# A change to a kernel

A Trainium2 kernel in raw Bass. Each change is traced through the code before it is run; then its result is given, and at the end why.

## The inputs

The reference program's inputs, by name, type and shape:

~~~text
L0_attn_a_x: float32 [4, 1024, 128]
L0_attn_a_w_wave: float32 [128, 24]
L0_attn_a_b_wave: float32 [24]
L0_attn_a_w_query: float32 [128, 128]
L0_attn_a_b_query: float32 [128]
L0_attn_a_key_weight: float32 [16]
L0_attn_a_w_se1: float32 [128, 32]
L0_attn_a_b_se1: float32 [32]
L0_attn_a_w_se2: float32 [32, 128]
L0_attn_a_b_se2: float32 [128]
L0_attn_a_w_out: float32 [128, 128]
L0_attn_b_W_in: float32 [128, 512]
L0_attn_b_W_A: float32 [256, 16]
L0_attn_b_W_B: float32 [256, 16]
L0_attn_b_W_C: float32 [256, 16]
L0_attn_b_W_out: float32 [256, 128]
L0_attn_b_norm_w: float32 [256]
L0_ffn_ln1_g: float32 [128]
L0_ffn_ln1_b: float32 [128]
L0_ffn_w_qkv: float32 [128, 384]
L0_ffn_b_qkv: float32 [384]
L0_ffn_w_o: float32 [128, 128]
L0_ffn_b_o: float32 [128]
L0_ffn_ln2_g: float32 [128]
L0_ffn_ln2_b: float32 [128]
L0_ffn_gate_w: float32 [128, 8]
L0_ffn_gate_b: float32 [8]
L0_ffn_W1: float32 [8, 128, 512]
L0_ffn_b1: float32 [8, 512]
L0_ffn_W2: float32 [8, 512, 128]
L0_ffn_b2: float32 [8, 128]
L1_attn_a_norm_w: float32 [128]
L1_attn_a_skip_w: float32 [256, 128]
L1_attn_a_in_w: float32 [256, 128]
L1_attn_a_conv_w: float32 [256, 4]
L1_attn_a_conv_b: float32 [256]
L1_attn_a_wd1: float32 [64, 256]
L1_attn_a_wd2: float32 [256, 64]
L1_attn_a_wd2_b: float32 [256]
L1_attn_a_wb: float32 [16, 256]
L1_attn_a_wc: float32 [16, 256]
L1_attn_a_A_log: float32 [256, 16]
L1_attn_a_W_D: float32 [256]
L1_attn_a_out_w: float32 [128, 256]
L1_attn_b_norm_w: float32 [128]
L1_attn_b_norm_b: float32 [128]
L1_attn_b_in_w: float32 [512, 128]
L1_attn_b_in_b: float32 [512]
L1_attn_b_conv_w: float32 [256, 1, 4]
L1_attn_b_conv_b: float32 [256]
L1_attn_b_xproj_w: float32 [33, 256]
L1_attn_b_A_log: float32 [16]
L1_attn_b_D: float32 [256]
L1_attn_b_out_w: float32 [128, 256]
L1_attn_b_out_b: float32 [128]
L1_ffn_gate_w: float32 [128, 8]
L1_ffn_gate_b: float32 [8]
L1_ffn_sw1: float32 [1, 128, 256]
L1_ffn_sb1: float32 [1, 256]
L1_ffn_sw2: float32 [1, 128, 128]
L1_ffn_sb2: float32 [1, 128]
L1_ffn_rw1: float32 [8, 128, 256]
L1_ffn_rb1: float32 [8, 256]
L1_ffn_rw2: float32 [8, 128, 128]
L1_ffn_rb2: float32 [8, 128]
L2_attn_a_attention_mask: int32 [4, 256]
L2_attn_a_ln_attn_g: float32 [128]
L2_attn_a_ln_attn_b: float32 [128]
L2_attn_a_Wq: float32 [128, 128]
L2_attn_a_bq: float32 [128]
L2_attn_a_Wk: float32 [128, 128]
L2_attn_a_bk: float32 [128]
L2_attn_a_Wv: float32 [128, 128]
L2_attn_a_bv: float32 [128]
L2_attn_a_ln_conv_g: float32 [128]
L2_attn_a_ln_conv_b: float32 [128]
L2_attn_a_conv_w: float32 [128, 32, 4]
L2_attn_a_conv_b: float32 [128]
L2_attn_a_ln_boom_g: float32 [128]
L2_attn_a_ln_boom_b: float32 [128]
L2_attn_a_Wb: float32 [512, 128]
L2_attn_a_bb: float32 [512]
L2_attn_a_Wu: float32 [128, 512]
L2_attn_a_bu: float32 [128]
L2_attn_b_W_qkv: float32 [384, 128]
L2_attn_b_b_qkv: float32 [384]
L2_attn_b_W_out: float32 [128, 128]
L2_attn_b_b_out: float32 [128]
L2_ffn_router_weight: float32 [16, 128]
L2_ffn_e_bias: float32 [16]
L2_ffn_gate_w: float32 [16, 64, 128]
L2_ffn_up_w: float32 [16, 64, 128]
L2_ffn_down_w: float32 [16, 128, 64]
L2_ffn_sh_gate_w: float32 [128, 128]
L2_ffn_sh_up_w: float32 [128, 128]
L2_ffn_sh_down_w: float32 [128, 128]
L3_attn_a_g_ln: float32 [128]
L3_attn_a_Wq: float32 [128, 128]
L3_attn_a_Wkv: float32 [128, 256]
L3_attn_a_Wo: float32 [128, 128]
L3_attn_b_Wq: float32 [128, 128]
L3_attn_b_Wk: float32 [128, 128]
L3_attn_b_Wv: float32 [128, 128]
L3_attn_b_Wo: float32 [128, 128]
L3_attn_b_Wg: float32 [16, 128]
L3_attn_b_bg: float32 [16]
L3_ffn_Wr: float32 [128, 32]
L3_ffn_br: float32 [32]
L3_ffn_Wg_s: float32 [128, 64]
L3_ffn_bg_s: float32 [64]
L3_ffn_Wu_s: float32 [128, 64]
L3_ffn_bu_s: float32 [64]
L3_ffn_Wd_s: float32 [64, 128]
L3_ffn_bd_s: float32 [128]
L3_ffn_Wg: float32 [32, 128, 64]
L3_ffn_bg: float32 [32, 64]
L3_ffn_Wu: float32 [32, 128, 64]
L3_ffn_bu: float32 [32, 64]
L3_ffn_Wd: float32 [32, 64, 128]
L3_ffn_bd: float32 [32, 128]
~~~

## The kernel

This version passes the check below. Parts that the changes do not touch are left out, as marked.

~~~python
from collections import namedtuple
from contextlib import ExitStack
import concourse.bass as bass
from concourse import mybir
F32 = mybir.dt.float32
BF16 = mybir.dt.bfloat16
I32 = mybir.dt.int32
U32 = mybir.dt.uint32
ALU = mybir.AluOpType
ACT = mybir.ActivationFunctionType
AX = mybir.AxisListType
BATCH, SEQ, C = 4, 1024, 128
TOKENS = BATCH * SEQ
TB = 512
# ... lines 15 to 22 left out
def norm(nc, name, src, dst, eps, center=True, gain=None, shift=None):
    nt = len(src)
    with ExitStack() as ctx:
# ... lines 26 to 66 left out
        def _(act):
# ... lines 68 to 71 left out
            with act.Fori(0, NTB // 2) as i:
# ... lines 73 to 80 left out
                for j in range(2):
                    act.wait_ge(s.var, i * 2 + j + 1)
                    act.wait_ge(s.rstd_ready, i * 2 + j + 1)
                    nc.scalar.activation(std[:, j, :], var_ps[:, j, :], ACT.Sqrt,
                                         bias=eps_col[:]).then_inc(s.std_ready, 1)
                if n_par:
                    for j in range(2):
# ... lines 88 to 90 left out
                        for t in range(nt):
                            nc.scalar.activation(dst[t][:, tok], dst[t][:, tok], ACT.Identity,
                                                 scale=par[:, 0, t:t + 1] if gain is not None else 1.0,
                                                 bias=par[:, 1, t:t + 1] if shift is not None else 0.0)
# ... lines 95 to 122 left out
def moe(nc, name, kind, h, x, w):
    cfg = MOE[kind]
    E, F, shared, glu = cfg["E"], cfg["F"], cfg["shared"], cfg["glu"]
    n_routed = E * F // 128
    tiles = ([-1] if shared else []) + list(range(n_routed))
    NT = len(tiles)
# ... lines 129 to 131 left out
    with ExitStack() as ctx:
# ... lines 133 to 217 left out
        def _(pe):
            pe.wait_ge(s.consts, CONSTS)
            pe.wait_ge(s.loads, 16 * len(loads))
            with pe.Fori(0, NTB) as b:
# ... lines 222 to 227 left out
                def project(n):
                    t = tiles[n]
                    rows = shared if t < 0 else 128
                    pe.wait_ge(s.gated_ready, b * NT + n + 1)
                    nc.tensor.matmul(gate_ps[0:rows, n % 2, :], sa[:] if t < 0 else wa[:, t, :], hb[:],
                                     start=True, stop=True).then_inc(s.gate, 1)
                    if glu:
                        pe.wait_ge(s.hid1_ready, b * NT + n + 1)
                        nc.tensor.matmul(up_ps[0:rows, n % 2, :], sbb[:] if t < 0 else wb[:, t, :], hb[:],
                                         start=True, stop=True).then_inc(s.up, 1)
# ... lines 238 to 243 left out
                def down(n):
# ... lines 245 to 247 left out
                    last = n == NT - 1
# ... lines 249 to 270 left out
        def _(act):
# ... lines 272 to 275 left out
            with act.Fori(0, NTB) as b:
                act.wait_ge(s.out_read, b + 1)
                nc.scalar.activation(hb[:], h[:, bass.ds(b * TB, TB)], ACT.Copy).then_inc(s.copied, 1)
                def gate(n):
# ... lines 280 to 283 left out
                    bias = 0.0
                    if t < 0 and shared_bias:
                        bias = bsa[0:rows, :]
                    elif t >= 0 and has_bias:
                        bias = ba[:, t:t + 1]
                    nc.scalar.activation(gated[0:rows, n % 2, :], gate_ps[0:rows, n % 2, :],
                                         ACT.Silu if glu else ACT.Relu, bias=bias).then_inc(s.gated_ready, 1)
                if kind in ("L0", "L1"):
                    act.wait_ge(s.route, b + 1)
                    nc.scalar.activation(rt[:], lg[:], ACT.Exp).then_inc(s.expd, 1)
# ... lines 294 to 299 left out
                nc.scalar.activation(wT[:], route_ps[0:E, :], ACT.Copy).then_inc(s.wt, 1)
# ... lines 301 to 303 left out
        def _(dve):
# ... lines 305 to 309 left out
            with dve.Fori(0, NTB) as b:
                CH = {"L0": 10, "L1": 9, "L2": 24, "L3": 7}[kind]
                links = [0]
                def link(ins):
                    links[0] += 1
                    ins.then_inc(s.chain, 1)
                    dve.wait_ge(s.chain, b * CH + links[0])
# ... lines 317 to 337 left out
                if kind in ("L0", "L1"):
                    link(add)
                    link(V.tensor_reduce(small[:, 0, :], lg[:], AX.X, ALU.max))
                    tt(lg[:], lg[:], wide(small[:, 0, :]), ALU.subtract).then_inc(s.route, 1)
# ... lines 342 to 354 left out
                elif kind == "L3":
# ... lines 356 to 358 left out
                    for q in range(SUB):
                        last = V.max(top8[:, q, :], rt[:, q, :])
                    link(last)
                    dve.nop(nofuse=True)
                    for q in range(SUB):
                        last = V.match_replace(rw[:, q, :], top8[:, q, :], rt[:, q, :], -1.0)
# ... lines 365 to 396 left out
                for n, t in enumerate(tiles):
# ... lines 398 to 401 left out
                    bias = 0.0
                    if t < 0 and shared_bias:
                        bias = bsb[0:rows, :]
                    elif t >= 0 and has_bias and glu:
                        bias = bb[:, t:t + 1]
                    if t < 0:
                        V.scalar_tensor_tensor(out=hid[0:rows, n % 2, :], in0=up_ps[0:rows, n % 2, :], scalar=bias,
# ... lines 409 to 413 left out
                    if glu:
                        V.scalar_tensor_tensor(out=hid1[:, n % 2, :], in0=up_ps[:, n % 2, :], scalar=bias,
# ... lines 416 to 418 left out
                    routed = n - (1 if shared else 0)
# ... lines 420 to 430 left out
                if shared and w.get("bias_sd") is not None:
# ... lines 432 to 436 left out
HEADS, DH = 16, 8
PARTS = 3
STACK = PARTS * PARTS * DH
MAXROW = 96
NEG = -1.0e30
def attention_inputs(nc, name, h, scratch, v_all, w):
    inter, bias = w["interleaved"], w.get("bq") is not None
    with ExitStack() as ctx:
# ... lines 445 to 447 left out
        v_ps = ctx.enter_context(nc.psum_tensor(f"{name}_v_ps", [128, TB], F32))
# ... lines 449 to 456 left out
        part = [sb(f"part{n}", [128, 2, TB], BF16) for n in range(PARTS)]
# ... lines 458 to 460 left out
        if bias:
            loads += [(bqk[:, 0:1], column(w["bq"])), (bqk[:, 1:2], column(w["bk"]))]
            if inter:
# ... lines 464 to 466 left out
        OUT = 16 * 2 * PARTS
        block = ctx.enter_context(nc.Block())
        @block.sync
        def _(sp):
            sp.sem_inc(s.written, 1)
            with nc.allow_non_contiguous_dma("biases, one value per partition"):
                for to, source in loads:
                    sp.dma_start(to, source).then_inc(s.loads, 16)
            with sp.Fori(0, BATCH) as b:
                for j in range(2):
                    for n, ready in enumerate((s.part1, s.part2, s.part3)):
                        sp.wait_ge(ready, b * 2 + j + 2)
                        for z in range(2):
                            if inter:
                                to = scratch[z, n, bass.ds(b * HEADS + j * 8, 8)].rearrange(
                                    "e d (u t) -> (d u) e t", u=16)
                                source = part[n][:, z, :].rearrange("p (e t) -> p e t", e=8)
                            else:
                                to = scratch[z, n, bass.ds(b * HEADS, HEADS)].rearrange(
                                    "e d p -> (e d) p")[:, j * TB:(j + 1) * TB]
                                source = part[n][:, z, :]
                            sp.dma_start(to, source).then_inc(s.written, 16)
            sp.wait_ge(s.written, OUT * NTB + 1)
        @block.gpsimd
        def _(pool):
# ... lines 492 to 494 left out
            with pool.Fori(0, BATCH) as b:
                for j in range(2):
# ... lines 497 to 499 left out
                    nc.gpsimd.tensor_tensor(rest[:], full[:], part[0][:], ALU.subtract).then_inc(s.rest_ready, 1)
# ... lines 501 to 503 left out
                    nc.gpsimd.tensor_tensor(rest2[:], rest[:], part[1][:], ALU.subtract).then_inc(s.rest2_ready, 1)
        @block.tensor
        def _(pe):
            pe.wait_ge(s.loads, 16 * len(loads))
            with pe.Fori(0, BATCH) as b:
                for j in range(2):
# ... lines 510 to 516 left out
                    if inter:
# ... lines 518 to 528 left out
        def _(act):
# ... lines 530 to 532 left out
            with act.Fori(0, BATCH) as b:
                for j in range(2):
                    k = b * 2 + j
                    act.wait_ge(s.v_read, k + 1)
                    nc.scalar.activation(hb[:], h[:, bass.ds(b * SEQ + j * TB, TB)], ACT.Copy).then_inc(s.copied, 1)
# ... lines 538 to 540 left out
                    for z in range(2):
                        a = nc.scalar.activation(full[:, z, :], qk_ps[:, z, :], ACT.Identity,
                                                 bias=bqk[:, z:z + 1] if bias else 0.0)
# ... lines 544 to 546 left out
                    nc.scalar.activation(part[0][:], full[:], ACT.Copy).then_inc(s.part1, 1)
        @block.vector
        def _(dve):
# ... lines 550 to 553 left out
            with dve.Fori(0, BATCH) as b:
                for j in range(2):
                    k = b * 2 + j
                    dve.wait_ge(s.v, k + 1)
                    if inter:
                        to = v_all[:, bass.ds(b * HEADS + j * 8, 8), :, 0:DH]
                        source = v_ps[:].rearrange("p (e k d) -> p e k d", e=8, k=8)
                        more = bv[:, 0:64].rearrange("p (k d) -> p k d", k=8).unsqueeze(1).to_broadcast([128, 8, 8, DH])
                        v = nc.vector.tensor_tensor(to, source, more, ALU.add)
                    else:
                        for q in range(4):
                            to = v_all[:, bass.ds(b * HEADS, HEADS), j * 4 + q, 0:DH]
                            source = v_ps[:, q * 128:(q + 1) * 128].rearrange("p (h d) -> p h d", d=DH)
                            if bias:
                                v = nc.vector.tensor_tensor(to, source, bv[:].rearrange("p (h d) -> p h d", d=DH),
                                                            ALU.add)
                            else:
                                v = nc.vector.tensor_copy(to, source)
# ... lines 572 to 578 left out
def attention(nc, name, scratch, v_all, target, w):
    causal, inter = w["causal"], w["interleaved"]
    GROUPS = BATCH * HEADS // 4
    SCALE = float(DH) ** -0.5
    with ExitStack() as ctx:
# ... lines 584 to 587 left out
        s_ps = ps("s_ps", [128, 2, 2, TB])
        max_ps = ps("max_ps", [128, 2, TB])
        o_ps = ps("o_ps", [128, TB])
        y_ps = ps("y_ps", [128, TB])
        qs = sb("qs", [128, 2, 4, SEQ], BF16)
        ks = sb("ks", [128, 2, 4, SEQ], BF16)
        vg = sb("vg", [128, 2, 4, 8, DH + 1])
        prob = sb("prob", [128, 2, 2, TB])
        halves = sb("halves", [128, 2, 16, 2])
        nmax = sb("nmax", [128, 16])
        nrest = sb("nrest", [128, 16])
        nrest2 = sb("nrest2", [128, 16])
        nparts = sb("nparts", [128, 16, PARTS], BF16)
        wo = sb("wo", [128, 4, 128])
        bo = sb("bo", [128, 1])
        total = sb("total", [128, 128])
        ident_bf = sb("ident_bf", [128, 128], BF16)
        zero_bf = sb("zero_bf", [128, TB], BF16)
        o_sb = sb("o_sb", [128, TB])
        inv = sb("inv", [128, TB])
        on = sb("on", [128, TB])
        mask_k = sb("mask_k", [128, 896], BF16) if causal else None
        mask_q = sb("mask_q", [128, 896], BF16) if causal else None
        s = semaphores(nc, name, "loads consts ones stacks0 stacks1 stack_used mx mx_read chain rows_ps rows vg_ready "
                                 "sc prob_ready pv o_copied sums inv_ready on_ready y y_read zeroed")
        stacks = (s.stacks0, s.stacks1)
        bias = w.get("bo") is not None
        LOADS = 16 * (16 + bias)
        STACKS = 16 * 4 * 6
        def units(half):
            return [(j, p) for j in range(4) for p in range(4) if not (causal and half == 0 and p >= 2)]
# ... lines 619 to 624 stand in the diff
        @block.sync
        def _(sp):
            with nc.allow_non_contiguous_dma("rows of heads of 8"):
                for g in range(4):
                    for j in range(4):
                        r = (4 * g + j) * DH
                        if g == 0 and j == 0:
                            sp.wait_ge(s.zeroed, 3)
                        sp.dma_start(wo[32 * j:32 * j + DH, g, :], w["wo"][r:r + DH, :]).then_inc(s.loads, 16)
                if bias:
                    sp.dma_start(bo[:], column(w["bo"])).then_inc(s.loads, 16)
            sp.sem_inc(s.stack_used, 2)
            with sp.Fori(0, GROUPS // 2) as i:
                for z in range(2):
                    sp.wait_ge(s.stack_used, i * 2 + z + 1)
                    for j in range(4):
                        head = bass.ds(i * 8 + z * 4 + j, 1)
                        for n in range(PARTS):
                            r = n * PARTS * DH
                            sp.dma_start(qs[r:r + 24, z, j, :],
                                         scratch[0, n:n + 1, head].rearrange("n e d p -> (n e) d p").to_broadcast(
                                             [PARTS, DH, SEQ])).then_inc(stacks[z], 16)
                            sp.dma_start(ks[r:r + 24, z, j, :],
                                         scratch[1, :, head].rearrange("n e d p -> (n e) d p")).then_inc(stacks[z], 16)
        @block.gpsimd
        def _(pool):
            pool.memset(wo[:], 0.0).then_inc(s.zeroed, 1)
            pool.memset(qs[:], 0.0).then_inc(s.zeroed, 1)
# ... lines 653 to 657 left out
            if causal:
                pool.memset(mask_k[:], 0.0).then_inc(s.consts, 1)
                pool.memset(mask_q[:], 0.0).then_inc(s.consts, 1)
                n = 5
            pool.wait_ge(s.consts, n)
            pool.affine_select(out=total[:].rearrange("p (j d) -> p j d", j=4), in_=total[:].rearrange(
                "p (j d) -> p j d", j=4), compare_op=ALU.not_equal, fill=1.0, base=-DH,
                pattern=[[-32, 4], [0, 32]], channel_multiplier=1).then_inc(s.consts, 1)
            pool.affine_select(out=ident_bf[:], in_=ident_bf[:], compare_op=ALU.not_equal, fill=1.0, base=0,
                               pattern=[[-1, 128]], channel_multiplier=1).then_inc(s.consts, 1)
            if causal:
                pool.affine_select(out=mask_k[:], in_=mask_k[:], compare_op=ALU.is_ge, fill=NEG, base=-384,
                                   pattern=[[1, 896]], channel_multiplier=-1).then_inc(s.consts, 1)
                pool.affine_select(out=mask_q[:], in_=mask_q[:], compare_op=ALU.is_ge, fill=NEG, base=384,
                                   pattern=[[-1, 896]], channel_multiplier=1).then_inc(s.consts, 1)
            pool.sem_inc(s.vg_ready, 2)
            with pool.Fori(0, GROUPS // 2) as i:
                for z in range(2):
                    pool.wait_ge(s.stack_used, i * 2 + z + 1)
                    nc.gpsimd.tensor_copy(vg[:, z], v_all[:, bass.ds(i * 8 + z * 4, 4)]).then_inc(s.vg_ready, 1)
        CONSTS = 9 if causal else 5
        @block.tensor
        def _(pe):
            pe.wait_ge(s.consts, CONSTS)
            pe.wait_ge(s.ones, 1)
# ... lines 683 to 692 stand in the diff
                    off = (q % 4) * 128
                    nc.tensor.matmul(out, ident_bf[:], mask_q[:, 384 - off:896 - off], start=True, stop=False)
# ... lines 695 to 715 stand in the diff
                    if diagonal:
                        off = (kt % 4) * 128
                        nc.tensor.matmul(s_ps[:, n % 2, e, :], ident_bf[:], mask_k[:, 384 - off:896 - off],
                                         start=True, stop=False)
                    mm = nc.tensor.matmul(s_ps[:, n % 2, e, :], ks[0:MAXROW + PARTS, z, j, kt * 128:(kt + 1) * 128],
# ... lines 721 to 843 stand in the diff
    add = outs[0].get("add", False)
    slots = 4 if n_out % 2 == 0 else 2
    with ExitStack() as ctx:
        def sb(n, shape):
            return ctx.enter_context(nc.sbuf_tensor(f"{name}_{n}", shape, F32))
        out_ps = ctx.enter_context(nc.psum_tensor(f"{name}_ps", [128, slots, TB], F32))
        weights = sb("weights", [128, n_out, nk, 128])
        bias = sb("bias", [128, n_out])
        s = semaphores(nc, name, "loads product taken")
        loads = []
        for n, o in enumerate(outs):
            o["rows"] = o["w"][0].shape[-1]
            for k in range(nk):
                kr = o["w"][k].shape[0]
                loads.append((weights[0:kr, n, k, 0:o["rows"]], o["w"][k]))
            if o.get("bias") is not None:
                loads.append((bias[0:o["rows"], n:n + 1], column(o["bias"])))
        block = ctx.enter_context(nc.Block())
        @block.sync
        def _(sp):
            with nc.allow_non_contiguous_dma("biases, one value per partition"):
                for to, source in loads:
                    sp.dma_start(to, source).then_inc(s.loads, 16)
        @block.tensor
        def _(pe):
            pe.wait_ge(s.loads, 16 * len(loads))
            with pe.Fori(0, BATCH) as b:
                for j in range(2):
                    tok = bass.ds(b * SEQ + j * TB, TB)
                    for n, o in enumerate(outs):
# ... lines 874 to 878 left out
                            mm = nc.tensor.matmul(out_ps[0:o["rows"], m % slots, :],
                                                  weights[0:kr, n, k, 0:o["rows"]], src[k][0:kr, tok],
                                                  start=(k == 0), stop=(k == nk - 1))
                        mm.then_inc(s.product, 1)
        def take(engine, compute):
            engine.sem_inc(s.taken, slots)
            engine.wait_ge(s.loads, 16 * len(loads))
            with engine.Fori(0, BATCH) as b:
                for j in range(2):
                    tok = bass.ds(b * SEQ + j * TB, TB)
                    for n, o in enumerate(outs):
# ... lines 890 to 894 left out
        if add:
            @block.vector
            def _(dve):
                def compute(n, o, dst, ps):
                    if o.get("bias") is None:
                        return nc.vector.tensor_tensor(dst, dst, ps, ALU.add)
                    return nc.vector.scalar_tensor_tensor(out=dst, in0=ps, scalar=bias[0:o["rows"], n:n + 1],
                                                          in1=dst, op0=ALU.add, op1=ALU.add)
                take(dve, compute)
        else:
            @block.scalar
            def _(act):
                def compute(n, o, dst, ps):
                    return nc.scalar.activation(
                        dst, ps, o.get("func", ACT.Identity),
                        bias=bias[0:o["rows"], n:n + 1] if o.get("bias") is not None else 0.0)
                take(act, compute)
    release(nc, s)
def causal_conv(nc, name, tiles, weight, shift):
    nt, taps = len(tiles), 4
    with ExitStack() as ctx:
# ... lines 916 to 920 left out
        s = semaphores(nc, name, "loads first chain summed done")
# ... lines 922 to 928 left out
        def _(act):
            act.wait_ge(s.loads, 32)
            with act.Fori(0, BATCH) as b:
                tok = bass.ds(b * SEQ, SEQ)
                for t in range(nt):
                    nc.scalar.activation(acc[:, t % 2], tiles[t][:, tok], ACT.Identity, bias=bt[:, t:t + 1],
                                         scale=wt[:, t, taps - 1:taps]).then_inc(s.first, 1)
                for t in range(nt):
                    act.wait_ge(s.summed, b * nt + t + 1)
                    act.nop(nofuse=True)
                    nc.scalar.activation(tiles[t][:, tok], acc[:, t % 2], ACT.Silu).then_inc(s.done, 1)
                    act.wait_ge(s.done, b * nt + t + 1)
        @block.vector
        def _(dve):
            dve.wait_ge(s.loads, 32)
            with dve.Fori(0, BATCH) as b:
                for t in range(nt):
                    dve.wait_ge(s.first, b * nt + t + 1)
                    for k in range(1, taps):
# ... lines 948 to 951 left out
                        if k < taps - 1:
                            v.then_inc(s.chain, 1)
                            dve.wait_ge(s.chain, b * (nt * 2) + t * 2 + k)
                    v.then_inc(s.summed, 1)
    release(nc, s)
def pointwise(nc, name, steps):
    s = semaphores(nc, name, "loads step")
    with ExitStack() as ctx:
        scalars, loads = {}, []
        for n, st in enumerate(steps):
# ... lines 962 to 966 left out
        def _(sp):
            with nc.allow_non_contiguous_dma("one value per partition"):
                for to, source in loads:
                    sp.dma_start(to, source).then_inc(s.loads, 16)
        @block.vector
        def _(dve):
            if loads:
                dve.wait_ge(s.loads, 16 * len(loads))
            with dve.Fori(0, BATCH) as b:
                tok = bass.ds(b * SEQ, SEQ)
                for n, st in enumerate(steps):
# ... lines 978 to 986 left out
def grouped_conv(nc, name, h, target, weight, shift):
    with ExitStack() as ctx:
        def sb(n, shape):
            return ctx.enter_context(nc.sbuf_tensor(f"{name}_{n}", shape, F32))
        ps = ctx.enter_context(nc.psum_tensor(f"{name}_ps", [128, 2, TB], F32))
# ... lines 992 to 1007 left out
        def _(pe):
            pe.wait_ge(s.loads, 80)
            with pe.Fori(0, BATCH) as b:
# ... lines 1011 to 1019 left out
        def _(dve):
            dve.sem_inc(s.taken, 2)
            dve.wait_ge(s.loads, 80)
            with dve.Fori(0, BATCH) as b:
                for j in range(2):
                    tok = bass.ds(b * SEQ + j * TB, TB)
                    dve.wait_ge(s.product, b * 2 + j + 1)
                    nc.vector.scalar_tensor_tensor(out=target[:, tok], in0=ps[:, j, :], scalar=bt[:],
                                                   in1=target[:, tok], op0=ALU.add, op1=ALU.add).then_inc(s.taken, 1)
    release(nc, s)
def pooled_mix(nc, name, q, k, v, target):
    with ExitStack() as ctx:
# ... lines 1032 to 1034 left out
        inv = sb("inv", [128, SEQ])
# ... lines 1036 to 1040 left out
        def _(pool):
            pool.iota(count[:], pattern=[[1, SEQ]], base=1, channel_multiplier=0).then_inc(s.consts, 1)
            pool.memset(one[:], 1.0).then_inc(s.consts, 1)
        @block.vector
        def _(dve):
# ... lines 1046 to 1049 left out
            V.reciprocal(inv[:], t1[:]).then_inc(s.setup, 1)
            dve.wait_ge(s.setup, 2)
            with dve.Fori(0, BATCH) as b:
                tok = bass.ds(b * SEQ, SEQ)
                steps = (
                    lambda: V.tensor_tensor_scan(t1[:], one[:], q[:, tok], 0.0, ALU.mult, ALU.add),
                    lambda: V.tensor_tensor(t1[:], t1[:], inv[:], ALU.mult),
                    lambda: V.tensor_tensor(t1[:], t1[:], k[:, tok], ALU.mult),
                    lambda: V.tensor_tensor_scan(t2[:], one[:], t1[:], 0.0, ALU.mult, ALU.add),
                    lambda: V.tensor_tensor(t2[:], t2[:], inv[:], ALU.mult),
                    lambda: V.tensor_tensor(t2[:], t2[:], v[:, tok], ALU.mult),
                    lambda: V.tensor_tensor(target[:, tok], target[:, tok], t2[:], ALU.add),
                )
                for n, step in enumerate(steps):
# ... lines 1064 to 1066 left out
def mean_gate(nc, name, xc, gate, w_c):
    with ExitStack() as ctx:
# ... lines 1069 to 1099 left out
        def _(act):
            act.sem_inc(s.c_ready, 2)
            act.sem_inc(s.g_ready, 2)
            with act.Fori(0, BATCH) as b:
                for j in range(2):
                    act.wait_ge(s.c_product, b * 2 + j + 1)
                    nc.scalar.activation(c[:, j, :], c_ps[:, j, :], ACT.Copy).then_inc(s.c_ready, 1)
# ... lines 1107 to 1111 left out
def selective_scan(nc, name, u, b_rows, c_rows, y, delta=None, a_log=None, decay_rows=None):
    N, NT = 16, 2
    shared_decay = decay_rows is not None
    with ExitStack() as ctx:
# ... lines 1116 to 1118 left out
        y_ps = ctx.enter_context(nc.psum_tensor(f"{name}_y_ps", [128, NT, 2, TB], F32))
# ... lines 1120 to 1125 left out
        hs = sb("hs", [128, SEQ])
        hc = sb("hc", [128, 2, SEQ])
        s = semaphores(nc, name, "loads consts a_step rows rows_read decay_ready bu_ready state hc_ready summed y_read")
        R = 3 if shared_decay else 2
# ... lines 1130 to 1152 left out
        def _(pe):
# ... lines 1154 to 1165 left out
            with pe.Fori(0, BATCH) as b:
                repeat(b, 0)
                for n in range(N):
                    if n + 1 < N:
                        repeat(b, n + 1)
                    for t in range(NT):
                        k = n * NT + t
                        pe.wait_ge(s.hc_ready, b * K + k + 3)
                        if n == 0:
                            pe.wait_ge(s.y_read, b * NT + t + 1)
# ... lines 1176 to 1180 left out
        def _(act):
# ... lines 1182 to 1189 left out
            with act.Fori(0, BATCH) as b:
                for n in range(N):
# ... lines 1192 to 1199 left out
                    if not shared_decay:
                        for t in range(NT):
# ... lines 1202 to 1204 left out
                            nc.scalar.activation(decay[:, k % 2], delta[t][:, bass.ds(b * SEQ, SEQ)], ACT.Exp,
                                                 scale=a_col[:, t, n:n + 1]).then_inc(s.decay_ready, 1)
# ... lines 1207 to 1309 left out
def gated_linear_attention(nc, name, q, k, v, gate, y):
    NT = 8
    with ExitStack() as ctx:
# ... lines 1313 to 1315 left out
        y_ps = ctx.enter_context(nc.psum_tensor(f"{name}_y_ps", [128, 2, TB], F32))
# ... lines 1317 to 1435 left out
SUBS = TB // 128
def wave_attention_weights(nc, name, h, rows, attn, index, p):
    WH, H, S = 3 * WAVE_HEADS, WAVE_HEADS, SAMPLES
    with ExitStack() as ctx:
# ... lines 1440 to 1458 left out
        sc = sb("sc", [128, SUBS * H, S])
        first = sb("first", [128, 1])
# ... lines 1461 to 1522 left out
        def _(dve):
# ... lines 1524 to 1536 left out
            with dve.Fori(0, BATCH) as b:
                for j in range(2):
# ... lines 1539 to 1557 left out
                    for f, (scale, shift) in enumerate(((15.0, 1.0), (16.0, 0.0), (9.5, 0.5))):
                        last = V.tensor_scalar(wave_f[:, f], wave_f[:, f], scale, shift, ALU.mult, ALU.add)
# ... lines 1560 to 1583 left out
                    for q in range(SUBS):
                        last = tt(sc[:, q * H:(q + 1) * H, :], rel[:, q].unsqueeze(1).to_broadcast([128, H, S]),
# ... lines 1586 to 1614 left out
def wave_gather(nc, name, rows, attn, index, out):
    NT, H, S = TOKENS // 128, WAVE_HEADS, SAMPLES
# ... lines 1617 to 1685 left out
    s = semaphores(nc, name, "done")
# ... lines 1687 to 1722 left out
def program(nc, a, x_dram, out_dram, stages):
    with ExitStack() as ctx:
# ... lines 1725 to 1732 left out
        scratch = nc.dram_tensor("heads", (2, PARTS, BATCH * HEADS, DH, SEQ), BF16, kind="Internal").ap()
        for n in stages:
            if n in (1, 3):
                p = sub_params(a, "L0_ffn_")
                norm(nc, f"n{n}", [x], [xn], 1e-5)
                with ExitStack() as inner:
                    h = inner.enter_context(nc.sbuf_tensor(f"h{n}", [128, TOKENS], F32))
                    v_all = inner.enter_context(nc.sbuf_tensor(f"v{n}", [128, BATCH * HEADS, 8, DH + 1], F32))
# ... lines 1741 to 1751 left out
            if n == 0:
                p = sub_params(a, "L0_attn_a_")
                norm(nc, f"n{n}", [x], [xn], 1e-5)
                with ExitStack() as inner:
                    tile = lambda m, r=128: inner.enter_context(nc.sbuf_tensor(f"{m}{n}", [r, TOKENS], F32))
                    o = tile("o")
                    rows = nc.dram_tensor("rows", (TOKENS, C), F32, kind="Internal").ap()
# ... lines 1759 to 1789 left out
            if n == 4:
                p = sub_params(a, "L1_attn_a_")
                norm(nc, f"n{n}", [x], [xn], 1e-5)
                with ExitStack() as inner:
# ... lines 1794 to 1804 left out
                    with ExitStack() as rows_ctx:
                        rows = {c: rows_ctx.enter_context(nc.sbuf_tensor(f"rows_{c}{n}", [16, TOKENS], F32))
# ... lines 1807 to 1864 left out
            if n == 10:
                p = sub_params(a, "L2_attn_b_")
                norm(nc, f"n{n}", [x], [xn], 1e-5)
                with ExitStack() as inner:
                    v_all = inner.enter_context(nc.sbuf_tensor(f"v{n}", [128, BATCH * HEADS, 8, DH + 1], F32))
# ... lines 1870 to 1874 left out
            if n == 12:
# ... lines 1876 to 1878 left out
                with ExitStack() as inner:
                    v_all = inner.enter_context(nc.sbuf_tensor(f"v{n}", [128, BATCH * HEADS, 8, DH + 1], F32))
# ... lines 1881 to 1943 left out
~~~

## The check

Each version is built for the chip and then run in the instruction-level simulator with its race detector on. The run must end, and the outputs must be finite and agree with the reference within bounds. A version can fail by a data race, a semaphore race, a deadlock, NaN or inf, wrong values, a read of memory that it has not written, or a refusal by the build. The simulator fills memory that was never written with NaN and refuses most reads of bytes that still belong to an earlier tile.

## Change 1, to the kernel above

~~~diff
--- before.py
+++ after.py
@@ -619,6 +619,10 @@
         def maxima(half):
             return [(j, half * 4 + q, kh) for j in range(4) for q in range(4) for kh in range(2)
                     if not (causal and kh == 1 and half == 0)]
+        def shared(half, n):
+            nm = len(maxima(1 - half))
+            return min(nm, -(-nm * (n + 1) // (len(units(half)) - 4)))
+        SUMS_AT, PROJECT_AT = (1, 4)
         NU = len(units(0)) + len(units(1))
         NM = len(maxima(0)) + len(maxima(1))
         block = ctx.enter_context(nc.Block())
@@ -683,10 +687,10 @@
             pe.wait_ge(s.loads, LOADS)
             nc.tensor.matmul(o_ps[:], zero_bf[:, 0:128], zero_bf[:], start=True, stop=True).then_inc(
                 s.pv, 1)
-            def maximum(i, z, half, n):
+            def maximum(G, z, half, n):
                 j, q, kh = maxima(half)[n]
                 k = n + (len(maxima(0)) if half else 0)
-                pe.wait_ge(s.mx_read, (i * 2 + z) * NM + k + 1)
+                pe.wait_ge(s.mx_read, G * NM + k + 1)
                 out = max_ps[:, n % 2, :]
                 diagonal = causal and kh == q // 4
                 if diagonal:
@@ -695,21 +699,20 @@
                 nc.tensor.matmul(out, qs[0:STACK, z, j, q * 128:(q + 1) * 128],
                                  ks[0:STACK, z, j, kh * TB:(kh + 1) * TB],
                                  start=not diagonal, stop=True).then_inc(s.mx, 1)
-            def turn(i, z, half, j2):
-                k = (i * 2 + z) * 4 + half * 2 + j2
+            def turn(G, half, j2):
                 if j2 == 0:
-                    pe.wait_ge(s.chain, ((i * 2 + z) * 2 + half) * 5 + 5)
-                pe.wait_ge(s.rows, k + 1)
+                    pe.wait_ge(s.chain, (G * 2 + half) * 5 + 5)
+                pe.wait_ge(s.rows, (G * 2 + half) * 2 + j2 + 1)
                 for jj in range(2):
                     for q in range(4):
                         mm = nc.tensor.matmul(max_ps[MAXROW:MAXROW + PARTS, jj, q * 128:(q + 1) * 128],
                                               nparts[:, (j2 * 2 + jj) * 4 + q, :], ident_bf[:],
                                               start=True, stop=True)
                 mm.then_inc(s.rows_ps, 1)
-            def scores(i, z, half, n):
+            def scores(G, z, half, n):
                 j, p = units(half)[n]
                 k = n + (len(units(0)) if half else 0)
-                pe.wait_ge(s.prob_ready, (i * 2 + z) * NU + k + 1)
+                pe.wait_ge(s.prob_ready, G * NU + k + 1)
                 for e in range(2):
                     kt = 2 * p + e
                     diagonal = causal and kt // 4 == half
@@ -721,123 +724,186 @@
                                           qs[0:MAXROW + PARTS, z, j, half * TB:(half + 1) * TB],
                                           start=not diagonal, stop=True)
                 mm.then_inc(s.sc, 1)
-            def values(i, z, half, n):
+            def values(G, z, half, n):
                 j, p = units(half)[n]
                 k = n + (len(units(0)) if half else 0)
-                pe.wait_ge(s.prob_ready, (i * 2 + z) * NU + k + 3)
+                pe.wait_ge(s.prob_ready, G * NU + k + 3)
                 if n == 0:
-                    pe.wait_ge(s.o_copied, (i * 2 + z) * 2 + half + 1)
+                    pe.wait_ge(s.o_copied, G * 2 + half + 1)
                 last_pair = max(pp for jj, pp in units(half) if jj == j)
                 for e in range(2):
                     mm = nc.tensor.matmul(o_ps[32 * j:32 * j + DH + 1, :], vg[:, z, j, 2 * p + e, :],
                                           prob[:, n % 2, e, :], start=(p == 0 and e == 0),
                                           stop=(p == last_pair and e == 1), skip_group_check=True)
                 mm.then_inc(s.pv, 1)
-            def project(i, z, half):
-                k = (i * 2 + z) * 2 + half
-                pe.wait_ge(s.o_copied, k + 2)
-                pe.wait_ge(s.y_read, k + 1)
+            def sums(it):
+                pe.wait_ge(s.o_copied, it + 2)
+                pe.wait_ge(s.y_read, it + 1)
                 nc.tensor.matmul(y_ps[:], total[:], o_sb[:], start=True, stop=True).then_inc(s.sums, 1)
-                pe.wait_ge(s.on_ready, k + 2)
-            def project2(i, z, half, g):
+            def project(it, g):
+                pe.wait_ge(s.on_ready, it + 2)
                 nc.tensor.matmul(y_ps[:], wo[:, g, :], on[:], start=True, stop=True).then_inc(s.y, 1)
-            def maximum_pass(i, z, half):
-                for n in range(len(maxima(half))):
-                    maximum(i, z, half, n)
-                for j2 in range(2):
-                    turn(i, z, half, j2)
-            with pe.Fori(0, GROUPS // 4) as b:
+            def operands(b, g):
+                pe.wait_ge(stacks[g % 2], (b * 2 + g // 2 + 1) * STACKS)
+                pe.wait_ge(s.vg_ready, b * 4 + g + 3)
+            def half_step(b, g, half, first, last):
+                G, z = b * 4 + g, g % 2
+                it = G * 2 + half
+                nu = len(units(half))
+                next_half, next_z, next_G = 1 - half, (z + half) % 2, G + half
+                done = 0
+                pe.wait_ge(s.rows, it * 2 + 2)
+                for n in range(nu):
+                    scores(G, z, half, n)
+                    if n == 0:
+                        pe.wait_ge(s.rows, it * 2 + 3)
+                    if n >= 1:
+                        values(G, z, half, n - 1)
+                    if n == 1 and not last and half == 1:
+                        operands(b, g + 1)
+                    while not last and done < shared(half, n):
+                        maximum(next_G, next_z, next_half, done)
+                        done += 1
+                    if n == SUMS_AT and not first:
+                        sums(it - 1)
+                    if n == PROJECT_AT and not first:
+                        project(it - 1, g if half else (g + 3) % 4)
+                    if n >= nu - 2 and not last:
+                        turn(next_G, next_half, n - (nu - 2))
+                values(G, z, half, nu - 1)
+                if half == 1:
+                    pe.sem_inc(s.stack_used, 1)
+            operands(0, 0)
+            for n in range(len(maxima(0))):
+                maximum(0, 0, 0, n)
+            for j2 in range(2):
+                turn(0, 0, j2)
+            for g in range(4):
+                for half in range(2):
+                    half_step(0, g, half, first=g + half == 0, last=False)
+            with pe.Fori(1, BATCH - 1) as b:
                 for g in range(4):
-                    i, z = b * 2 + g // 2, g % 2
-                    pe.wait_ge(stacks[z], (i + 1) * STACKS)
-                    pe.wait_ge(s.vg_ready, i * 2 + z + 3)
                     for half in range(2):
-                        maximum_pass(i, z, half)
-                        pe.wait_ge(s.rows, (i * 2 + z) * 4 + half * 2 + 3)
-                        n_units = len(units(half))
-                        for n in range(n_units + 1):
-                            if n < n_units:
-                                scores(i, z, half, n)
-                            if n >= 1:
-                                values(i, z, half, n - 1)
-                        project(i, z, half)
-                        project2(i, z, half, g)
-                    pe.sem_inc(s.stack_used, 1)
+                        half_step(b, g, half, first=False, last=False)
+            for g in range(4):
+                for half in range(2):
+                    half_step(BATCH - 1, g, half, first=False, last=g == 3 and half == 1)
+            sums(GROUPS * 2 - 1)
+            project(GROUPS * 2 - 1, 3)
         @block.scalar
         def _(act):
             act.sem_inc(s.rows, 1)
             act.sem_inc(s.prob_ready, 2)
             act.sem_inc(s.o_copied, 1)
             act.wait_ge(s.consts, CONSTS)
-            with act.Fori(0, GROUPS // 2) as i:
+            def rows(G, z, half, j2):
+                act.wait_ge(s.rows_ps, (G * 2 + half) * 2 + j2 + 1)
+                nc.scalar.activation(qs[MAXROW:MAXROW + PARTS, z, 2 * j2:2 * j2 + 2, half * TB:(half + 1) * TB],
+                                     max_ps[MAXROW:MAXROW + PARTS, :, :], ACT.Copy).then_inc(s.rows, 1)
+            def half_step(G, z, half, last):
+                nu = len(units(half))
+                base = G * NU + (len(units(0)) if half else 0)
+                for n in range(nu):
+                    act.wait_ge(s.sc, base + n + 1)
+                    act.wait_ge(s.pv, base + n)
+                    nc.scalar.activation(prob[:, n % 2], s_ps[:, n % 2], ACT.Exp,
+                                         scale=SCALE).then_inc(s.prob_ready, 1)
+                    if n >= nu - 2 and not last:
+                        rows(G + half, (z + half) % 2, 1 - half, n - (nu - 2))
+                act.wait_ge(s.pv, base + nu + 1)
+                act.wait_ge(s.on_ready, G * 2 + half + 1)
+                nc.scalar.activation(o_sb[:], o_ps[:], ACT.Copy).then_inc(s.o_copied, 1)
+            for j2 in range(2):
+                rows(0, 0, 0, j2)
+            with act.Fori(0, GROUPS // 2 - 1) as i:
                 for z in range(2):
                     for half in range(2):
-                        for j2 in range(2):
-                            act.wait_ge(s.rows_ps, (i * 2 + z) * 4 + half * 2 + j2 + 1)
-                            nc.scalar.activation(
-                                qs[MAXROW:MAXROW + PARTS, z, 2 * j2:2 * j2 + 2, half * TB:(half + 1) * TB],
-                                max_ps[MAXROW:MAXROW + PARTS, :, :], ACT.Copy).then_inc(s.rows, 1)
-                        n_units = len(units(half))
-                        for n in range(n_units):
-                            k = (i * 2 + z) * NU + n + (len(units(0)) if half else 0)
-                            act.wait_ge(s.sc, k + 1)
-                            act.wait_ge(s.pv, k)
-                            nc.scalar.activation(prob[:, n % 2], s_ps[:, n % 2], ACT.Exp,
-                                                 scale=SCALE).then_inc(s.prob_ready, 1)
-                        k = (i * 2 + z) * NU + n_units + (len(units(0)) if half else 0)
-                        act.wait_ge(s.pv, k + 1)
-                        act.wait_ge(s.inv_ready, (i * 2 + z) * 2 + half + 1)
-                        nc.scalar.activation(o_sb[:], o_ps[:], ACT.Copy).then_inc(s.o_copied, 1)
+                        half_step(i * 2 + z, z, half, last=False)
+            for z in range(2):
+                for half in range(2):
+                    half_step(GROUPS - 2 + z, z, half, last=z == 1 and half == 1)
         @block.vector
         def _(dve):
             dve.sem_inc(s.mx_read, 2)
-            dve.sem_inc(s.inv_ready, 1)
             dve.sem_inc(s.on_ready, 1)
             dve.sem_inc(s.y_read, 1)
             dve.wait_ge(s.loads, LOADS)
             V = nc.vector
             dve.wait_ge(s.zeroed, 3)
             V.memset(ks[MAXROW:MAXROW + PARTS], 1.0).then_inc(s.ones, 1)
-            with dve.Fori(0, BATCH) as b:
+            def maximum(G, half, n):
+                j, q, kh = maxima(half)[n]
+                k = G * NM + n + (len(maxima(0)) if half else 0)
+                dve.wait_ge(s.mx, k + 1)
+                V.reduce_max(halves[:, 0, j * 4 + q % 4, kh:kh + 1], max_ps[:, n % 2, :],
+                             AX.X).then_inc(s.mx_read, 1)
+            def split_maxima(G, half):
+                it = G * 2 + half
+                dve.wait_ge(s.mx_read, (G + half) * NM + (0 if half else len(maxima(0))) + 2)
+                hs = halves[:, 0, :, 0:1 if causal and half == 0 else 2]
+                V.tensor_reduce(nmax[:], hs, AX.X, ALU.max, negate=True).then_inc(s.chain, 1)
+                dve.wait_ge(s.chain, it * 5 + 1)
+                V.tensor_copy(nparts[:, :, 0], nmax[:]).then_inc(s.chain, 1)
+                dve.wait_ge(s.chain, it * 5 + 2)
+                V.tensor_tensor(nrest[:], nmax[:], nparts[:, :, 0], ALU.subtract).then_inc(s.chain, 1)
+                dve.wait_ge(s.chain, it * 5 + 3)
+                V.tensor_copy(nparts[:, :, 1], nrest[:]).then_inc(s.chain, 1)
+                dve.wait_ge(s.chain, it * 5 + 4)
+                V.tensor_tensor(nparts[:, :, 2], nrest[:], nparts[:, :, 1], ALU.subtract).then_inc(s.chain, 1)
+            def normalise(it):
+                dve.wait_ge(s.sums, it + 1)
+                V.reciprocal(inv[:], y_ps[:]).then_inc(s.inv_ready, 1)
+                dve.wait_ge(s.inv_ready, it + 1)
+                V.tensor_tensor(on[:], o_sb[:], inv[:], ALU.mult).then_inc(s.on_ready, 1)
+            def add_output(b, g, half):
+                it = (b * 4 + g) * 2 + half
+                dve.wait_ge(s.y, it + 1)
+                if inter:
+                    to = target[:, bass.ds(b * SEQ, SEQ)].rearrange("p (t u) -> p u t", u=16)[
+                        :, 8 * half:8 * half + 8, :]
+                    source = y_ps[:].rearrange("p (u t) -> p u t", u=8)
+                else:
+                    to = target[:, bass.ds(b * SEQ + half * TB, TB)]
+                    source = y_ps[:]
+                if bias and g == 0:
+                    V.scalar_tensor_tensor(out=to, in0=source, scalar=bo[:], in1=to, op0=ALU.add,
+                                           op1=ALU.add).then_inc(s.y_read, 1)
+                else:
+                    V.tensor_tensor(to, to, source, ALU.add).then_inc(s.y_read, 1)
+            def half_step(b, g, half, first, last):
+                G = b * 4 + g
+                it = G * 2 + half
+                done = 0
+                for n in range(len(units(half))):
+                    while not last and done < shared(half, n):
+                        maximum(G + half, 1 - half, done)
+                        done += 1
+                    if n == SUMS_AT and not first:
+                        normalise(it - 1)
+                    if n == PROJECT_AT and not first:
+                        if half:
+                            add_output(b, g, 0)
+                        elif g:
+                            add_output(b, g - 1, 1)
+                        else:
+                            add_output(b - 1, 3, 1)
+                if not last:
+                    split_maxima(G + half, 1 - half)
+            for n in range(len(maxima(0))):
+                maximum(0, 0, n)
+            split_maxima(0, 0)
+            for g in range(4):
+                for half in range(2):
+                    half_step(0, g, half, first=g + half == 0, last=False)
+            with dve.Fori(1, BATCH - 1) as b:
                 for g in range(4):
-                    i, z = b * 2 + g // 2, g % 2
                     for half in range(2):
-                        it = (i * 2 + z) * 2 + half
-                        nm = len(maxima(half))
-                        for n, (j, q, kh) in enumerate(maxima(half)):
-                            k = (i * 2 + z) * NM + n + (len(maxima(0)) if half else 0)
-                            dve.wait_ge(s.mx, k + 1)
-                            V.reduce_max(halves[:, 0, j * 4 + q % 4, kh:kh + 1], max_ps[:, n % 2, :],
-                                         AX.X).then_inc(s.mx_read, 1)
-                        k = (i * 2 + z) * NM + nm + (len(maxima(0)) if half else 0)
-                        dve.wait_ge(s.mx_read, k + 2)
-                        hs = halves[:, 0, :, 0:1 if causal and half == 0 else 2]
-                        V.tensor_reduce(nmax[:], hs, AX.X, ALU.max, negate=True).then_inc(s.chain, 1)
-                        dve.wait_ge(s.chain, it * 5 + 1)
-                        V.tensor_copy(nparts[:, :, 0], nmax[:]).then_inc(s.chain, 1)
-                        dve.wait_ge(s.chain, it * 5 + 2)
-                        V.tensor_tensor(nrest[:], nmax[:], nparts[:, :, 0], ALU.subtract).then_inc(s.chain, 1)
-                        dve.wait_ge(s.chain, it * 5 + 3)
-                        V.tensor_copy(nparts[:, :, 1], nrest[:]).then_inc(s.chain, 1)
-                        dve.wait_ge(s.chain, it * 5 + 4)
-                        V.tensor_tensor(nparts[:, :, 2], nrest[:], nparts[:, :, 1], ALU.subtract).then_inc(s.chain, 1)
-                        dve.wait_ge(s.sums, it + 1)
-                        V.reciprocal(inv[:], y_ps[:]).then_inc(s.inv_ready, 1)
-                        dve.wait_ge(s.inv_ready, it + 2)
-                        V.tensor_tensor(on[:], o_sb[:], inv[:], ALU.mult).then_inc(s.on_ready, 1)
-                        dve.wait_ge(s.y, it + 1)
-                        if inter:
-                            to = target[:, bass.ds(b * SEQ, SEQ)].rearrange("p (t u) -> p u t", u=16)[
-                                :, 8 * half:8 * half + 8, :]
-                            source = y_ps[:].rearrange("p (u t) -> p u t", u=8)
-                        else:
-                            to = target[:, bass.ds(b * SEQ + half * TB, TB)]
-                            source = y_ps[:]
-                        if bias and g == 0:
-                            V.scalar_tensor_tensor(out=to, in0=source, scalar=bo[:], in1=to, op0=ALU.add,
-                                                   op1=ALU.add).then_inc(s.y_read, 1)
-                        else:
-                            V.tensor_tensor(to, to, source, ALU.add).then_inc(s.y_read, 1)
+                        half_step(b, g, half, first=False, last=False)
+            for g in range(4):
+                for half in range(2):
+                    half_step(BATCH - 1, g, half, first=False, last=g == 3 and half == 1)
+            normalise(GROUPS * 2 - 1)
+            add_output(BATCH - 1, 3, 1)
     release(nc, s)
 def project(nc, name, src, outs):
     n_out, nk = len(outs), len(src)
~~~

### Trace

1. Hunks in order.
- Hunk 1 adds `shared(half, n)` and `SUMS_AT, PROJECT_AT = (1, 4)`.
- Hunks 2 and 3 rename `i * 2 + z` to `G` in TensorE's `maximum`, `turn` and `scores`; the `rows` value is unchanged.
- Hunk 4, TensorE: `sums`/`project` are deferred one half-step; the next half's `maximum` and `turn` are interleaved with `scores`/`values`; prologue, `Fori(1, BATCH - 1)`, epilogue. Touches `max_ps`, `s_ps`, `o_ps`, `y_ps`, `stacks`, `vg_ready`, `rows`, `stack_used`.
- Hunk 4, ScalarE: `rows` moves into the last two units; the wait before the `o_sb` copy changes from `inv_ready` to `on_ready`.
- Hunk 4, VectorE: the seed of `inv_ready` goes; the same interleaving.

2. `shared`. Non-causal: 16 units and 32 maxima per half; `shared` = ceil(32(n+1)/12) = 3, 6, 8, ..., 32 at n=11. Causal half 0: nu=8, nm=32, 8(n+1), 32 at n=3. Causal half 1: nu=16, nm=16, 16 at n=11. All maxima are issued before the turns at nu-2, and `PROJECT_AT` 4 is below 6. Both engines use the same function, so counts agree.

3. `rows` and `rows_ps`. Seed 1; the copies of half-step `it` bring `rows` to 2it+2 and 2it+3. `half_step` waits `it * 2 + 2` before `scores` n=0 and `it * 2 + 3` after it. The j2=0 copy writes heads 0 and 1 of `qs[MAXROW:...]`; unit 0 reads head j=0, so the first wait suffices. `turn` for it+1 waits (it+1)*2+j2+1: 2it+3 for j2=0, 2it+4 for j2=1, the copy of the j2=0 turn. For it=0, n=14: ScalarE runs exp 14, then `rows` j2=0 on `rows_ps` ≥ 3, which the turn at n=14 delivers. At n=15 TensorE issues `scores` 15, `values` 14, then the turn waiting `rows` ≥ 4. No cycle.

4. `max_ps` reuse. The first maximum for it+1 comes after `pe.wait_ge(s.rows, it * 2 + 3)`, so both ScalarE reads of partitions 96 to 98 have finished. `turn` j2=0 waits `chain` ≥ 5(it+1)+5, behind `split_maxima`, which waits `mx_read`: G*NM+len(maxima(0))+2 for half 0, (G+1)*NM+2 for half 1. Non-causal G=0: 34 and 66, all reads. The rewrite of `nparts` for it+2 follows maxima issued after `rows` ≥ 2it+5, hence after the turns that read it completed. Closed by those waits.

5. `o_sb`, `on`, `y_ps`. `on_ready` has seed 1 and equals it+2 after `normalise(it)`. The copy of `it` waits `on_ready` ≥ it+1, so the multiply of it-1 that reads `o_sb` is done. `sums(it-1)` at n=1 waits `o_copied` ≥ it+1 (copy it-1) and `y_read` ≥ it (`add_output` of it-2). `project(it-1)` waits `on_ready` ≥ it+1, after the reciprocal read `y_ps`. `on` is rewritten after `sums(it)`, which waited for the add of it-1, itself after `project(it-1)`. `inv_ready` without seed: it+1 is the own reciprocal. `values` n=0 waits `o_copied` ≥ it+1. The weight index `g if half else (g + 3) % 4` matches `add_output`'s group; the `b - 1` case at b=0 is excluded by `first`. Ordered throughout.

6. Cross order TensorE/VectorE, it=1. VectorE at n=1: maxima 3 to 5, then `normalise(0)` on `sums` ≥ 1. TensorE at n=1 issues the same maxima, each needing the read two back, then `sums(0)`. At n=2 the maxima need only reads that VectorE issues ahead of `normalise`. The same holds at n=4. No deadlock here.

7. `stack_used`. It has seed 2 from SP, and `pe.sem_inc(s.stack_used, 1)` now directly follows `values(G, z, half, nu - 1)` when half is 1. SP's trip for group G+2 waits `i * 2 + z + 1` = G+3; GpSimd waits the same value and then runs `tensor_copy(vg[:, z], ...)`. After group 0 the count is 3, releasing the writes into slot z=0 of `qs`, `ks` and `vg`.

Question: are the TensorE reads of slot 0 complete when the increment fires? `sem_inc` is attached to no matmul. The Trainium skill, "PSUM — Partial Sum Buffer", states that a sequencer-only instruction waits only for earlier instructions to be dispatched, so an increment placed behind a matmul can fire while the matmul is in flight. Only the waits TensorE has passed order the increment.
- `qs`/`ks`: `values` 15 waits `prob_ready` ≥ base+15+3, which is exp 15, which waited `sc` for `scores` 15. Those reads are complete.
- `vg`: the matmuls of `values` 15 read `vg[:, z, j, 2 * p + e, :]` with j=3, p=3, after the last TensorE wait. Their `pv` increment is awaited by ScalarE only. exp 15 waits `pv` ≥ base+15, which with the seed of 1 covers units through 13, so `values` 14 is not covered either.

The removed code placed `project` before the increment, with `pe.wait_ge(s.o_copied, k + 2)`; that copy waited `pv` for the last unit. That wait now sits in `sums(it - 1)` of the next half-step, after the increment. GpSimd's write of `vg[:, 0]` for group 2 (all four heads, all eight key tiles) therefore has no order against the matmul reads of `vg[:, 0, 3, 6:8, :]` for group 0. GpSimd has no other printed wait in that loop. This is a write against an unordered read in SBUF, first met at the end of G=0, half 1, in causal and non-causal calls alike.

8. `operands`. `operands(b, g + 1)` for g=3 gives stack 0, (2b+3)*STACKS; group 4b+4 has i=2b+2, so (i+1)=2b+3 agrees; `vg_ready` ≥ 4b+7 = G+1+3. For G=1 the wait for group 2 comes at half 1, n=1, after group 0's increment. `vg_ready` ≥ G+4 cannot be met by a later copy, since copy G+2 needs the increment of G, issued afterwards. The ScalarE write to `qs[96:99]` slot z' follows the turns, behind these waits; the DMAs write rows 0 to 71 only.

9. Loop totals. TensorE and VectorE: 8 + 2×8 + 8 = 32 half-steps. ScalarE: 7 trips × 4 + 4 = 32, epilogue G=14, 15. Final `sums(31)` waits `o_copied` ≥ 33, `y_read` ≥ 32; both are reached. No buffer grows, and operands keep their engines and memories. Whether the builder accepts `Fori` starting at 1 is not shown by the printed lines.

10. Weighing. Counts, values and wait cycles close in steps 2 to 6, 8 and 9. The one open fault is step 7: the detached `stack_used` increment lost the `o_copied` wait ahead of it, so the GpSimd copy into `vg` is unordered with the last `values` matmuls on every schedule. The race detector should report a data race on `vg` at the third group's copy.

Verdict before the run: it fails with a data race (chance of passing: 10 in 100).

### Result

The version failed with a data race.

~~~text
RaceCondition: Single-core race (core 0)
READ(a1_ks) without proper synchronization with prior op WRITE(a1_ks) that updates a1_stacks1 to 32, but this READ only waited on a1_stacks1 >= 0 since its last clear or decrement (72 increments before that are not counted). The prior op is SDMA packets on HWDGE queue of SP (qSPDynamicHW) engines 0,1,2 (#117 on engine 0).
Prior Instruction I-2429 :  SP DMACopy out=[dt.bfloat16@a1_ks_set+4096:[[8192, 24], [1, 1], [1, 1024]], R64[SP_bcreg0_lo:SP_bcreg0_hi]] in=[dt.bfloat16@heads_set:R[SP_tmp_2427][[524288, 3], [1024, 8], [1, 1024]], R64[SP_bcreg0_lo:SP_bcreg0_hi]] queue=qSPDynamicHW mode=Copy oob_is_err=True cce_op=AluOpType.bypass single_packet=False ant_dge_precooked=False  update:S[a1_stacks1]+=16
Current Instruction I-2844 :  PE Matmult wait:S[a1_mx_read]>=65 out=[dt.float32@a1_max_ps_set:[[1024, 128], [1, 512]]] in=[dt.bfloat16@a1_ks_set+4096:[[8192, 72], [1, 512]], dt.bfloat16@a1_qs_set+4096:[[8192, 72], [1, 128]]] start_tensor_calc=True stop_tensor_calc=True tile_size=(128, 128) tile_position=(0, 0)  update:S[a1_mx]++1
~~~

## Trying a fix

The message sets a TensorE read of `a1_ks` at +4096, slot 1, against SP's load; the reader's own wait is `mx_read` >= 65. With 64 maxima per group, `G * NM + k + 1` makes it group 1's first maximum. It is issued in group 0, half 1, n=0: `shared(1, 0)` is 3, so three maxima read slot 1 there. `operands(b, g + 1)` first runs at n=1, too late; hence `a1_stacks1` >= 0. Step 8 checked that call's totals, not its place. The changed line `if n == 1 and not last and half == 1:` must fire at n=0, ahead of the loop. Step 7's early `stack_used` release is a separate order fault: it belongs behind the `o_copied` wait in `sums`, which needs no extra wait.

~~~diff
--- before.py
+++ after.py
@@ -760,5 +760,5 @@
                     if n >= 1:
                         values(G, z, half, n - 1)
-                    if n == 1 and not last and half == 1:
+                    if n == 0 and not last and half == 1:
                         operands(b, g + 1)
                     while not last and done < shared(half, n):
@@ -767,4 +767,6 @@
                     if n == SUMS_AT and not first:
                         sums(it - 1)
+                        if half == 0:
+                            pe.sem_inc(s.stack_used, 1)
                     if n == PROJECT_AT and not first:
                         project(it - 1, g if half else (g + 3) % 4)
@@ -772,6 +774,4 @@
                         turn(next_G, next_half, n - (nu - 2))
                 values(G, z, half, nu - 1)
-                if half == 1:
-                    pe.sem_inc(s.stack_used, 1)
             operands(0, 0)
             for n in range(len(maxima(0))):
~~~

Both operand waits now precede the first maximum of the next group. Each release follows `o_copied` >= it+1, so the previous group's `vg` matmuls are complete. The new risk is a deadlock: group G+1's loads need `stack_used` >= G+2, reached by the release in half 0 of G, before the wait in half 1. Releases total 15; with the seed that gives 17, and the largest wait is 16. A fault hidden so far remains possible. Chance of passing: 85 in 100.

The patched version passed the check.

The pass confirms that the operand wait, ahead of the first maximum, cures the race on `ks`; the patched version was not run on a chip. The moved `stack_used` release was not tested alone, so its need is not proven by a run. With it, the next loads into a slot are released only at n=1 of the next group's half 0. "Step 8 checked that call's totals, not its place" is false: step 8 places the call at "half 1, n=1" and compares it with group 0's increment.

## Why change 1 failed

The original ran `pe.wait_ge(stacks[z], (i + 1) * STACKS)` before each group's first maximum.

The rule is in the Trainium skill, "DMA: Bandwidth & Descriptors": data counts as landed only at the full completion increment. A chip is therefore exposed too: a late load gives maxima from what the slot held before.

For the `vg` fault, a detached increment is ordered after the earlier matmuls here only by waits its engine has passed; the original passed `o_copied` first.

The trace in hindsight. Failure was forecast rightly, from another fault. Step 7 decided it with an unordered `vg` write, which holds by the code but comes later and is not the reported pair. Step 8 noted the wait at "half 1, n=1" and step 2 gave `shared` = 3 at n=0; the two were never compared.

Step 10 is false in "The one open fault is step 7": the unguarded reads of slot 1 were open as well. Its "a data race on `vg` at the third group's copy" named the wrong tensor and a later point.

Step 9's doubt rested on unprinted builder behaviour; the run settles it, since `Fori(1, BATCH - 1)` built. Whether the detector flags `vg` was not run: the patched version mends both faults at once.

To carry over. When the next group's work is interleaved into the current loop, find the first trip that reads the next slot (here from `shared(half, 0)`) and check that a wait, direct or through another engine, orders that read after whatever fills the slot (here the DMA semaphore in `stacks`).
